# A change to a kernel

A Trainium2 kernel in raw Bass. Each change is traced through the code before it is run; then its result is given, and at the end why.

## The inputs

From the reference program:

~~~python
kernel_name = 'mk_seq_postln_d1_jaxref_r4_318cc2'
_drawn_inputs = setup_inputs
def setup_inputs(seed: int=0):
    np.random.seed(seed)
    _w = jnp.asarray
    def _L0_attn_setup():
        import jax, jax.numpy as jnp
        import numpy as np
        key = jax.random.key(seed)
        ks = jax.random.split(key, 5)
        B, S, D = (1, 1024, 512)
        H, Dh = (16, 128)
        scale = 1.0 / np.sqrt(D).astype(np.float32)
        return {'x': jax.random.normal(ks[0], (B, S, D), dtype=jnp.float32), 'W_K': jax.random.normal(ks[1], (H, Dh, D), dtype=jnp.float32) * scale, 'W_Q': jax.random.normal(ks[2], (H, Dh, D), dtype=jnp.float32) * scale, 'W_V': jax.random.normal(ks[3], (H, Dh, D), dtype=jnp.float32) * scale, 'W_O': jax.random.normal(ks[4], (D, H * Dh), dtype=jnp.float32) * scale}
    _L0_attn_in = _L0_attn_setup()
    def _L0_ffn_setup():
        import jax, jax.numpy as jnp
        import numpy as np
        B, T = (1, 128)
        DIM = 512
        MOE_INTER = 352
        N_EXPERTS = 64
        TOPK = 6
        N_SHARED = 2
        SHARED_INTER = N_SHARED * MOE_INTER
        CAPACITY = 128
        ROUTE_SCALE = 1.0
        key = jax.random.key(seed)
        ks = jax.random.split(key, 8)
        def w(k, shape, fan_in):
            return jax.random.normal(k, shape, jnp.float32) * fan_in ** (-0.5)
        return {'x': jax.random.normal(ks[0], (B, T, DIM), jnp.float32), 'gate_w': w(ks[1], (N_EXPERTS, DIM), DIM), 'w1': w(ks[2], (N_EXPERTS, MOE_INTER, DIM), DIM), 'w2': w(ks[3], (N_EXPERTS, DIM, MOE_INTER), MOE_INTER), 'w3': w(ks[4], (N_EXPERTS, MOE_INTER, DIM), DIM), 'sw1': w(ks[5], (SHARED_INTER, DIM), DIM), 'sw2': w(ks[6], (DIM, SHARED_INTER), SHARED_INTER), 'sw3': w(ks[7], (SHARED_INTER, DIM), DIM)}
    _L0_ffn_in = _L0_ffn_setup()
    _d = {'L0_attn_x': _L0_attn_in['x'], 'L0_attn_W_K': _L0_attn_in['W_K'], 'L0_attn_W_Q': _L0_attn_in['W_Q'], 'L0_attn_W_V': _L0_attn_in['W_V'], 'L0_attn_W_O': _L0_attn_in['W_O'], 'L0_ffn_gate_w': _L0_ffn_in['gate_w'], 'L0_ffn_w1': _L0_ffn_in['w1'], 'L0_ffn_w2': _L0_ffn_in['w2'], 'L0_ffn_w3': _L0_ffn_in['w3'], 'L0_ffn_sw1': _L0_ffn_in['sw1'], 'L0_ffn_sw2': _L0_ffn_in['sw2'], 'L0_ffn_sw3': _L0_ffn_in['sw3']}
    _x0 = _d['L0_attn_x']
    _d['L0_attn_x'] = jax.random.normal(jax.random.fold_in(jax.random.key(seed), 1), (1, 2048, 512), dtype=_x0.dtype)
    del _x0
    return _d
def setup_inputs(seed=0):
    import zlib
    import numpy as np
    out = dict(_drawn_inputs(seed))
    spreads = {}
    factors = {}
    for name, (base, spread) in spreads.items():
        noise = np.random.default_rng([zlib.crc32(name.encode()), seed]).standard_normal(out[name].shape)
        drawn = base * np.exp(spread * noise) if base else spread * noise
        out[name] = jnp.asarray(drawn.astype(out[name].dtype))
    for name, factor in factors.items():
        out[name] = (out[name] * factor).astype(out[name].dtype)
    return out
~~~

## The kernel

This version passes the check below. Parts that the changes do not touch are left out, as marked.

~~~python
from contextlib import ExitStack
import numpy as np
import concourse.bass as bass
from concourse import mybir
P = 128
F32 = mybir.dt.float32
F32R = mybir.dt.float32r
BF16 = mybir.dt.bfloat16
I32 = mybir.dt.int32
U32 = mybir.dt.uint32
ALU = mybir.AluOpType
ACT = mybir.ActivationFunctionType
AX_X = mybir.AxisListType.X
SEQ, DM, HEADS, DH = 2048, 512, 16, 128
EXPERTS, INTER, TOPK, CAPACITY = 64, 352, 6, 128
SHARED_PARTS = 2
EPS = 1e-5
MASKED = -1.0e10
LOG_LEAST = -87.3365
DT = DM // P
CHUNK = 512
CHUNKS = SEQ // CHUNK
RPC = CHUNK // P
TILES = SEQ // P
PAIRS = HEADS // 2
SCALE = float(1.0 / np.sqrt(np.float32(DH)))
INTER_TILES = [(0, 128), (128, 128), (256, 96)]
SLOTS = EXPERTS * CAPACITY
# ... lines 29 to 34 stand in the diff
def split_x(nc, xT, x_parts):
    with ExitStack() as ctx:
        raw = ctx.enter_context(nc.sbuf_tensor("x_raw", [P, CHUNKS, DT * CHUNK], F32))
        hi = ctx.enter_context(nc.sbuf_tensor("x_split_hi", [P, CHUNKS, DT * CHUNK], F32R))
        lo = ctx.enter_context(nc.sbuf_tensor("x_split_lo", [P, CHUNKS, DT * CHUNK], F32R))
        loaded = [ctx.enter_context(nc.semaphore(f"x_loaded{c}")) for c in range(CHUNKS)]
        hi_made = ctx.enter_context(nc.semaphore("x_hi_made"))
        lo_made = ctx.enter_context(nc.semaphore("x_lo_made"))
        stored = ctx.enter_context(nc.semaphore("x_parts_stored"))
        block = ctx.enter_context(nc.Block())
        @block.sync
        def _(sp):
            for c in range(CHUNKS):
                sp.dma_start(raw[:, c], xT[c]).then_inc(loaded[c], 16)
            for c in range(CHUNKS):
                sp.wait_ge(hi_made, c + 1)
                sp.dma_start(x_parts[c, 0], hi[:, c].bitcast(F32)).then_inc(stored, 16)
# ... lines 52 to 66 left out
def attention_plan():
# ... lines 68 to 90 left out
    for u in range(len(units) + 1):
        behind = tiles_of(u - 1) if u else []
        per = -(-len(behind) // RPC)
        norm_at = RPC - 1 if u < len(units) else 1
        for r in range(RPC):
            first, last = between(u, r)
# ... lines 97 to 108 left out
def attention(nc, x_parts, w_qkv, z_dram, gathered_x):
    plan, units = attention_plan()
    BANKS = 4
    TURNS = 3
    jobs = []
    for step in plan:
# ... lines 115 to 133 left out
    rows = [s[1:] for s in plan if s[0] == "row"]
# ... lines 135 to 141 left out
    with ExitStack() as ctx:
        def sb(name, shape, dt):
            return ctx.enter_context(nc.sbuf_tensor(name, shape, dt))
        def ps(name, shape, dt=F32):
            return ctx.enter_context(nc.psum_tensor(name, shape, dt))
        def sem(name):
            return ctx.enter_context(nc.semaphore(name))
# ... lines 149 to 266 left out
            def project(i, job):
                act.wait_ge(job_ready, after(i, n_jobs, job_at[job] + 1))
                nc.scalar.activation(proj_dst(0, job), bank[:, job_at[job] % BANKS], ACT.Copy).then_inc(proj_hi, 1)
# ... lines 270 to 342 left out
            def project(i, job):
                dve.wait_ge(proj_hi, after(i, n_proj, proj_at[job] + 1))
                nc.vector.tensor_tensor(proj_dst(1, job), bank[:, job_at[job] % BANKS],
                                        proj_dst(0, job).bitcast(F32), ALU.subtract).then_inc(proj_lo, 1)
# ... lines 347 to 411 left out
        def _(pe):
# ... lines 413 to 428 left out
            def project(i, job):
                kind, c, m = job
                if job in early:
                    pe.wait_ge(x_in, i * (32 * CHUNKS) + 32 * (CHUNKS + 1))
                    pe.wait_ge(w_split, i * DT + 2 * DT)
                else:
                    pe.wait_ge(x_in, i * (32 * CHUNKS) + 32 * (c + 1))
                dst = take(i, job_at[job])
                if kind == "v":
                    for t in range(2):
                        rows_ = slice((2 * m + t) * P, (2 * m + t + 1) * P)
                        for dt in range(DT):
                            for a, b in PASSES:
                                mark = nc.tensor.matmul(dst[:, t * 2 * DH:(t + 1) * 2 * DH],
                                                        x_sb[:, a, dt, rows_], w_sb[b][:, dt, 4 * DH:],
                                                        start=(dt == 0 and (a, b) == PASSES[0]),
                                                        stop=(dt == DT - 1 and (a, b) == PASSES[-1]))
                else:
                    first = (2 * m + "qk".index(kind)) * DH
                    for dt in range(DT):
                        for a, b in PASSES:
                            mark = nc.tensor.matmul(dst, w_sb[a][:, dt, first:first + DH], x_sb[:, b, dt, :],
                                                    start=(dt == 0 and (a, b) == PASSES[0]),
                                                    stop=(dt == DT - 1 and (a, b) == PASSES[-1]))
                mark.then_inc(job_ready, 1)
            for job in early:
                project(-1, job)
            with pe.Fori(0, PAIRS) as i:
                def scores(h, c, r):
# ... lines 458 to 460 left out
                    for kc in range(c + 1):
                        n = job_at["s", h, c, r, kc]
                        dst = take(i, n)
# ... lines 464 to 472 left out
                def turn(s):
                    _, h, c, j = s
                    n, u = turn_at[s], unit_at[h, c]
                    first = max(0, j - RPC * c)
# ... lines 477 to 483 left out
                def value(s):
                    _, h, c, j = s
                    n = turn_at["turn", h, c, j]
                    first = max(0, j - RPC * c)
# ... lines 488 to 499 left out
                for step in plan:
# ... lines 501 to 508 left out
                    if step[0] == "norm":
                        dst = take(i, job_at[step])
                        pe.wait_ge(diag_done, after(i, n_units, unit_at[step[1:]] + 1))
                        for part in range(2):
                            mark = nc.tensor.matmul(dst, ones[:], diag[part][:].rearrange("p r n -> p (r n)"),
                                                    start=part == 0, stop=part == 1)
                        mark.then_inc(job_ready, 1)
def project_and_route(nc, z_dram, w_o, gate_w, x_rows, x1_dram, x1T_parts, gathered_x, routes):
    slot_of, gate_of = routes
    BIG = 1 << 20
    with ExitStack() as ctx:
        def sb(name, shape, dt=F32):
            return ctx.enter_context(nc.sbuf_tensor(name, shape, dt))
        def ps(name, shape, dt=F32):
# ... lines 523 to 532 stand in the diff
        z_raw = sb("z_raw", [P, 2, HEADS, P])
        z = [sb(f"z_{n}", [P, 2, HEADS, P], F32R) for n in ("hi", "lo")]
        xr = sb("xr", [P, 2, DM])
        y = sb("y", [P, DM])
        x1 = sb("x1", [P, NB, DM])
        x1T = sb("x1T", [P, 2, DT, P])
        xT_part = [sb(f"x1T_{n}", [P, 2, DT, P], F32R) for n in ("hi", "lo")]
        stats = sb("stats", [P, 6])
        mv = sb("mv", [P, 2])
        small = sb("small", [P, 16])
        eps = sb("eps", [P, 1])
# ... lines 544 to 547 left out
        gate = sb("gate", [P, TOPK])
# ... lines 549 to 556 left out
        slot = sb("slot", [P, 2, TOPK], U32)
# ... lines 558 to 570 left out
        waited = sem("waited3")
# ... lines 572 to 584 left out
        rooted = sem("rooted")
# ... lines 586 to 600 left out
        rows_left = sem("rows_left")
        ln_chain = sem("ln_chain3")
        route_chain = sem("route_chain")
        block = ctx.enter_context(nc.Block())
# ... lines 605 to 614 stand in the diff
            nc.gpsimd.memset(before_bf[:], 1.0).then_inc(pool_step, 1)
            nc.gpsimd.iota(iota_i[:], pattern=[[1, EXPERTS]], base=0, channel_multiplier=0).then_inc(pool_const, 1)
            pool.wait_ge(pool_step, 2)
            nc.gpsimd.affine_select(out=ident[:], in_=ident[:], compare_op=ALU.not_equal, fill=1.0,
                                    base=0, pattern=[[-1, P]], channel_multiplier=1).then_inc(pool_const, 1)
            nc.gpsimd.affine_select(out=before_bf[:], in_=before_bf[:], compare_op=ALU.is_gt, fill=0.0,
                                    base=0, pattern=[[1, P]], channel_multiplier=-1).then_inc(pool_const, 1)
            flat = gathered_x.rearrange("e c d -> (e c) d")
            last_slot = nc.gpsimd.to_reg(SLOTS - 1)
            with pool.Fori(0, TILES // NB) as i:
                for k in range(NB):
                    wait_apart(pool, waited, placed, done(i, k))
                    for n in range(TOPK):
                        nc.gpsimd.indirect_dma_start(
                            flat, bass.IndirectOffsetOnAxis(ap=slot[:, k % 2, n:n + 1], axis=0), x1[:, k], None,
                            bounds_check=last_slot, oob_is_err=False).then_inc(moved, 16)
                    pool.wait_ge(moved, done(i, k, 16 * TOPK))
                    pool.sem_inc(rows_left, 1)
# ... lines 633 to 648 left out
            def step(i, k):
                if exists(i, k - 1):
                    t = i * NB + (k - 1)
                    if exists(i, k + 1):
                        sp.wait_ge(out_read, done(i, k - 1))
                        load_x(i, k + 1)
                    sp.wait_ge(x1_ready, done(i, k - 1))
                    sp.dma_start(x1_dram[bass.ds(t * P, P)], x1[:, (k - 1) % NB]).then_inc(x1_stored[(k - 1) % NB], 16)
                if exists(i, k + 2):
                    sp.wait_ge(z_lo, done(i, k))
                    load_z(i, k + 2)
                if exists(i, k - 1):
                    sp.wait_ge(t_split, done(i, k - 1))
                    for part in range(2):
                        sp.dma_start(x1T_parts[bass.ds(t, 1), part].rearrange("a p n -> (a p) n"),
                                     xT_part[part][:, (k - 1) % 2].rearrange("p t n -> p (t n)").bitcast(F32)
                                     ).then_inc(t_stored[(k - 1) % 2], 16)
# ... lines 666 to 703 left out
            def step(i, k):
                if exists(i, k - 1):
                    root(i, k - 1)
                if exists(i, k - 2):
                    exponentials(i, k - 2)
                if exists(i, k + 1):
                    split_z(i, k + 1)
                if exists(i, k - 1):
                    turned(i, k - 1)
# ... lines 713 to 725 left out
        def _(pe):
            def project(i, k, heads):
                if heads[0] == 0:
                    pe.wait_ge(z_lo, done(i, k))
                    if exists(i, k - 2):
                        pe.wait_ge(out_read, done(i, k - 2))
                for h in heads:
                    if isinstance(i, int) and k == 0 and h % GROUP == 0:
                        pe.wait_ge(wo_split, h // GROUP + 1)
                    for m, n in PASSES:
                        mark = nc.tensor.matmul(o_ps[:, k % 2], z[m][:, k % 2, h], wo[n][:, h],
                                                start=h == 0 and (m, n) == PASSES[0],
                                                stop=h == HEADS - 1 and (m, n) == PASSES[-1])
                if heads[-1] == HEADS - 1:
                    mark.then_inc(out_ready, 1)
            def turn(i, k):
                pe.wait_ge(x1_ready, done(i, k))
                if exists(i, k - 1):
                    pe.wait_ge(t_split, done(i, k - 1))
# ... lines 745 to 747 left out
            def counts(i, k):
                pe.wait_ge(chosen_ready, done(i, k))
                if exists(i, k - 1):
                    pe.wait_ge(c_read, done(i, k - 1))
                nc.tensor.matmul(c_ps[:, 0], before_bf[:], chosen_bf[:], start=True, stop=True)
                nc.tensor.matmul(c_ps[:, 1], ones_bf[:], chosen_bf[:], start=True, stop=True).then_inc(c_ready, 1)
            def logits(i, k):
                pe.wait_ge(t_read, done(i, k))
                if exists(i, k - 1):
                    pe.wait_ge(l_read, done(i, k - 1))
                for d in range(DT):
                    mark = nc.tensor.matmul(l_ps[:], x1T[:, k % 2, d], gw[:, d], start=d == 0, stop=d == DT - 1)
# ... lines 760 to 772 stand in the diff
            pe.wait_ge(dve_const, 3)
            pe.wait_ge(gw_in, 16)
            for k in range(NB):
                step(0, k)
            with pe.Fori(0, LOOPS) as i:
                for k in range(NB, 2 * NB):
                    step(i, k)
            for k in range(TILES - NB, TILES + 2):
                step(0, k)
        @block.vector
        def _(dve):
            made = {}
            def chained(sem, i, k, per, start):
                made[sem] = start
                def link(ins, apart=False):
                    made[sem] += 1
                    ins.then_inc(sem, 1)
# ... lines 790 to 794 left out
            def split_wo(g):
                dve.wait_ge(wo_hi, g + 1)
                part = slice(g * GROUP, (g + 1) * GROUP)
# ... lines 798 to 803 left out
            def normalise(i, k):
                link = chained(ln_chain, i, k, LN_STEPS, 0)
                dve.wait_ge(out_ready, done(i, k))
                dve.wait_ge(x_in[k % 2], i * (16 * NB // 2) + 16 * (k // 2 + 1))
                nc.vector.tensor_tensor(y[:], o_ps[:, k % 2], xr[:, k % 2], ALU.add).then_inc(out_read, 1)
                dve.wait_ge(out_read, done(i, k))
                link(nc.vector.bn_stats(stats[:], y[:]), apart=True)
                link(nc.vector.bn_aggr(mv[:], stats[:]))
                link(nc.vector.tensor_scalar(small[:, 1:2], mv[:, 1:2], EPS, None, ALU.add))
                dve.wait_ge(rooted, done(i, k))
                link(nc.vector.reciprocal(small[:, 2:3], small[:, 0:1]))
                newton(nc, link, small)
                assert made[ln_chain] == LN_STEPS, made[ln_chain]
                if exists(i, k - NB):
                    dve.wait_ge(x1_stored[k % NB], i * 16 + 16 * (k // NB))
                    dve.wait_ge(rows_left, done(i, k - NB))
                nc.vector.tensor_scalar(x1[:, k % NB], y[:], mv[:, 0:1], small[:, 2:3], ALU.subtract,
                                        ALU.mult).then_inc(x1_ready, 1)
# ... lines 822 to 854 left out
            def places(i, k):
# ... lines 856 to 877 left out
            def step(i, k):
                if exists(i, k - 1):
                    normalise(i, k - 1)
                if exists(i, k - 2):
                    choose(i, k - 2)
                if exists(i, k + 1):
                    split_z(i, k + 1)
                if exists(i, k - 2):
                    gates(i, k - 2)
                if exists(i, k - 1):
                    split_x1T(i, k - 1)
                if exists(i, k - 2):
                    places(i, k - 2)
# ... lines 891 to 903 left out
            with dve.Fori(0, LOOPS) as i:
                for k in range(NB, 2 * NB):
                    step(i, k)
            for k in range(TILES - NB, TILES + 2):
                step(0, k)
def newton(nc, step, s):
    step(nc.vector.tensor_tensor(s[:, 6:7], s[:, 2:3], s[:, 2:3], ALU.mult))
    step(nc.vector.scalar_tensor_tensor(s[:, 7:8], s[:, 6:7], -0.5, s[:, 1:2], ALU.mult, ALU.mult))
# ... lines 912 to 918 stand in the diff
        def ps(name, shape, dt=F32):
            return ctx.enter_context(nc.psum_tensor(name, shape, dt))
        def sem(name):
            return ctx.enter_context(nc.semaphore(name))
        BODIES = 8
        NE = EXPERTS // BODIES
        NS = TILES * SHARED_PARTS // BODIES
        UNITS = [("s", u // 3) if u % 3 == 2 else ("e", 2 * (u // 3) + u % 3) for u in range(NE + NS)]
        NU = len(UNITS)
        unit_of = {unit: u for u, unit in enumerate(UNITS)}
        PIECES = [(2 * INTER, P)] * DT + [(DM, rows) for _, rows in INTER_TILES]
# ... lines 930 to 960 left out
        ys_sb = sb("ys_sb", [P, 2, DM])
# ... lines 962 to 965 left out
        ys_ps = ps("ys_ps", [P, DM])
# ... lines 967 to 974 left out
        NT = len(tjobs)
# ... lines 976 to 987 left out
        t_hi = sem("t4_hi")
        t_lo = sem("t4_lo")
        up_ready = sem("up_ready")
        silu_ready = sem("silu_ready")
# ... lines 992 to 997 stand in the diff
        block = ctx.enter_context(nc.Block())
        def job_before(n):
            return n == 0
        def dst_of(part, n, p, up, down):
            cols, rows = PIECES[p]
            return up[part][:, n, p, :] if p < DT else down[part][0:rows, n, p - DT, :]
        def weights(up_src, down_src, p):
            cols, rows = PIECES[p]
            if p < DT:
                return up_src[:, :, p, :].rearrange("a p n -> (a p) n")
            first = INTER_TILES[p - DT][0]
            return down_src[:, first:first + rows, :].rearrange("a p n -> (a p) n")
        def raw_of(buffer, slot, p):
            cols, rows = PIECES[p]
            return buffer[0:rows, slot, 0:cols]
        @block.gpsimd
        def _(pool):
            nc.gpsimd.memset(ident[:], 0.0).then_inc(pool_step, 1)
            pool.wait_ge(pool_step, 1)
            nc.gpsimd.affine_select(out=ident[:], in_=ident[:], compare_op=ALU.not_equal, fill=1.0,
                                    base=0, pattern=[[-1, P]], channel_multiplier=1).then_inc(pool_const, 1)
# ... lines 1019 to 1025 left out
        def _(sp):
# ... lines 1027 to 1032 left out
            def load_rows(i, u):
                n = UNITS[u][1]
                back = t_at["x", unit_of["e", (n - 2) % NE]] - (NT if n < 2 else 0)
                sp.wait_ge(t_ready, after(i, NT, back + 1))
# ... lines 1037 to 1040 left out
            with sp.Fori(0, BODIES) as i:
                load_rows(i, 0)
                for u, (kind, n) in enumerate(UNITS):
                    if u + 1 < NU and UNITS[u + 1][0] == "e":
                        load_rows(i, u + 1)
                    if kind == "s" and n % 2 == 0:
                        s = n // 2
                        back = unit_of["s", (2 * s - 3) % NS] - (NU if s < 2 else 0)
                        sp.wait_ge(up_ready, after(i, NU, back + 1))
                        for part in range(2):
# ... lines 1051 to 1056 stand in the diff
                        load_piece((i * NE + piece[0]) % EXPERTS if piece[0] >= NE else i * NE + piece[0], q)
            for slot in range(SLOTS_RAW):
                sp.wait_ge(raw_in[slot], PER_SLOT * (BODIES + 1))
        @block.scalar
# ... lines 1061 to 1067 stand in the diff
            def split_piece(i, q):
                n, p = pieces[q]
                back = unit_of["e", (n - 2) % NE] - (NU if n < 2 else 0)
                act.wait_ge(up_ready if p < DT else down_ready, after(i, NU, back + 1))
                act.wait_ge(raw_in[q % SLOTS_RAW], after(i, PER_SLOT, 16 * (q // SLOTS_RAW) + 16))
                nc.scalar.activation(dst_of(0, n % 2, p, up_w, down_w), raw_of(raw, q % SLOTS_RAW, p),
                                     ACT.Copy).then_inc(w_hi, 1)
            def split_shared(k):
                half, p = k // NP, k % NP
                act.wait_ge(s_in[k % 2], 16 * (k // 2) + 16)
                nc.scalar.activation(dst_of(0, half, p, s_up, s_down), raw_of(s_raw, k % 2, p),
                                     ACT.Copy).then_inc(s_hi, 1)
            def turned(i, job):
# ... lines 1081 to 1083 left out
                if job[0] == "x":
                    e = UNITS[u][1]
                    back = unit_of["e", (e - 2) % NE] - (NU if e < 2 else 0)
                    act.wait_ge(up_ready, after(i, NU, back + 1))
                    nc.scalar.activation(eT[0][:, e % 2], t_ps[:, n % 2], ACT.Copy).then_inc(t_hi, 1)
                else:
                    v = (u - 2) - (NU if job_before(n) else 0)
                    act.wait_ge(down_ready, after(i, NU, v + 1))
                    nc.scalar.activation(hT[0][:, u % 2, 0:2 * P], t_ps[:, n % 2, 0:2 * P], ACT.Copy)
                    nc.scalar.activation(hT[0][0:96, u % 2, 2 * P:3 * P], t_ps[0:96, n % 2, 2 * P:3 * P],
                                         ACT.Copy).then_inc(t_hi, 1)
            def result(i, u, wrapped):
# ... lines 1096 to 1103 stand in the diff
                    act.wait_ge(y_read, after(i, NE, n + 1 - (NE if wrapped else 0)))
                    e = i * NE + (n - (NE if wrapped else 0))
                    act.dma_start(y_dram[bass.ds(e, 1)].rearrange("a p n -> (a p) n"), y_sb[:, n % 2]
# ... lines 1107 to 1118 stand in the diff
                        turned(i, ("h", (u - 1) % NU))
                    if u == 0 and kind == "e":
                        turned(i, ("x", 0))
                    if not (first and u < 2):
                        result(i, (u - 2) % NU, u < 2)
                    mine = [pieces.index(piece) for piece in pieces_of_step[u]]
                    for q in mine[:3]:
                        split_piece(i, q)
                    act.wait_ge(up_ready, after(i, NU, u + 1))
                    act.wait_ge(h_ready, after(i, NU, u - 1))
                    nc.scalar.activation(act_sb[:, u % 2], h_ps[:, u % 2, 0, 0:INTER], ACT.Silu).then_inc(silu_ready, 1)
                    if u + 1 < NU and UNITS[u + 1][0] == "e":
                        turned(i, ("x", u + 1))
                    for q in mine[3:]:
                        split_piece(i, q)
                    if first:
                        for k in shared_of_step.get(u, ()):
                            split_shared(k)
# ... lines 1137 to 1139 left out
            with act.Fori(1, BODIES) as i:
                body(i, False)
            turned(BODIES, ("h", NU - 1))
            result(BODIES, NU - 2, True)
            result(BODIES, NU - 1, True)
            for n in range(2):
                act.wait_ge(y_stored[n], (16 * NE // 2) * (BODIES + 1))
                act.wait_ge(ys_stored[n], (16 * NS // 4) * (BODIES + 1))
        @block.vector
        def _(dve):
# ... lines 1150 to 1155 stand in the diff
                nc.vector.tensor_tensor(dst_of(1, n % 2, p, up_w, down_w), raw_of(raw, q % SLOTS_RAW, p),
                                        dst_of(0, n % 2, p, up_w, down_w).bitcast(F32),
                                        ALU.subtract).then_inc(w_lo, 1)
            def split_shared(k):
                half, p = k // NP, k % NP
                dve.wait_ge(s_hi, k + 1)
                nc.vector.tensor_tensor(dst_of(1, half, p, s_up, s_down), raw_of(s_raw, k % 2, p),
                                        dst_of(0, half, p, s_up, s_down).bitcast(F32),
                                        ALU.subtract).then_inc(s_lo, 1)
            def turned(i, job):
# ... lines 1166 to 1168 left out
                if job[0] == "x":
                    e = UNITS[u][1]
                    nc.vector.tensor_tensor(eT[1][:, e % 2], t_ps[:, n % 2], eT[0][:, e % 2].bitcast(F32),
                                            ALU.subtract).then_inc(t_lo, 1)
                else:
                    nc.vector.tensor_tensor(hT[1][:, u % 2, 0:2 * P], t_ps[:, n % 2, 0:2 * P],
                                            hT[0][:, u % 2, 0:2 * P].bitcast(F32), ALU.subtract)
                    nc.vector.tensor_tensor(hT[1][0:96, u % 2, 2 * P:3 * P], t_ps[0:96, n % 2, 2 * P:3 * P],
                                            hT[0][0:96, u % 2, 2 * P:3 * P].bitcast(F32),
                                            ALU.subtract).then_inc(t_lo, 1)
            def body(i, first):
                for u, (kind, n) in enumerate(UNITS):
                    if not (first and u == 0):
# ... lines 1182 to 1187 stand in the diff
                    dve.wait_ge(silu_ready, i * NU + (u + 1))
                    job = t_at["h", (u - 2) % NU]
                    if u >= 2:
                        dve.wait_ge(t_ready, after(i, NT, job + 1))
                    elif u == 1:
                        dve.wait_ge(t_ready, after(i, NT, 1))
                    else:
                        dve.wait_ge(t_ready, after(i, NT, t_at["h", NU - 2] + 1 - NT))
                    nc.vector.tensor_tensor(h_sb[:, u % 2], act_sb[:, u % 2], h_ps[:, u % 2, 1, 0:INTER],
                                            ALU.mult).then_inc(h_ready, 1)
# ... lines 1198 to 1201 left out
                    if first:
                        for k in shared_of_step.get(u, ()):
                            split_shared(k)
            for q in EARLY:
                split_piece(-1, q)
            body(0, True)
# ... lines 1208 to 1213 stand in the diff
            pe.sem_inc(up_ready, NU)
            pe.sem_inc(down_ready, NU)
            pe.wait_ge(pool_const, 1)
            def turn(i, job):
# ... lines 1218 to 1220 left out
                if job[0] == "x":
                    e = UNITS[u][1]
# ... lines 1223 to 1226 left out
                else:
                    pe.wait_ge(h_ready, after(i, NU, u + 1 - (NU if job_before(n) else 0)))
# ... lines 1229 to 1232 left out
            def up(i, u, first_body):
                kind, n = UNITS[u]
# ... lines 1235 to 1255 left out
            def down(i, u, wrapped, first_body=False):
                kind, n = UNITS[u]
                pe.wait_ge(t_lo, after(i, NT, t_at["h", u]))
                if kind == "e":
                    pe.wait_ge(y_read, after(i, NE, n - (NE if wrapped else 0)))
                    pe.wait_ge(w_lo, after(i, NQ, piece_at(n, NP - 1) + 1 - (NQ if wrapped else 0)))
                    dst, rhs, opens, closes = y_ps, [down_w[m][:, n % 2] for m in range(2)], True, True
                else:
# ... lines 1264 to 1267 left out
                    dst, rhs, opens, closes = ys_ps, [s_down[m][:, n % 2] for m in range(2)], n % 2 == 0, n % 2 == 1
# ... lines 1269 to 1274 left out
                mark.then_inc(down_ready, 1)
            def body(i, first):
                for u, (kind, n) in enumerate(UNITS):
                    if not (first and u == 0):
                        turn(i, ("h", (u - 1) % NU))
                    if u == 0 and kind == "e":
                        turn(i, ("x", 0))
                    up(i, u, first)
                    if u + 1 < NU and UNITS[u + 1][0] == "e":
                        turn(i, ("x", u + 1))
                    if not (first and u == 0):
                        down(i, (u - 1) % NU, u == 0, first)
            body(0, True)
            with pe.Fori(1, BODIES) as i:
# ... lines 1289 to 1409 stand in the diff
    x_parts = dram("x_parts", [CHUNKS, 2, P, DT * CHUNK])
    z_dram = dram("z_dram", [TILES, P, HEADS, P])
    gathered_x = dram("gathered_x", [EXPERTS, CAPACITY, DM])
# ... lines 1413 to 1419 stand in the diff
    ):
# ... lines 1421 to 1428 stand in the diff
        return a["L0_attn_x"].reshape(SEQ, DM)
    if name == "xT":
        return a["L0_attn_x"].reshape(CHUNKS, CHUNK, DT, P).transpose(0, 3, 2, 1).reshape(CHUNKS, P, DT * CHUNK)
    if name == "w_qkv":
        qk = np.stack([a["L0_attn_W_Q"], a["L0_attn_W_K"]], 1).reshape(PAIRS, 4 * DH, DM)
        v = a["L0_attn_W_V"].reshape(PAIRS, 2 * DH, DM)
# ... lines 1435 to 1464 left out
~~~

## The check

Each version is built for the chip and then run in the instruction-level simulator with its race detector on. The run must end, and the outputs must be finite and agree with the reference within bounds. A version can fail by a data race, a semaphore race, a deadlock, NaN or inf, wrong values, a read of memory that it has not written, or a refusal by the build. The simulator fills memory that was never written with NaN and refuses most reads of bytes that still belong to an earlier tile.

## Change 1, to the kernel above

~~~diff
--- before.py
+++ after.py
@@ -29,6 +29,11 @@
 PASSES = ((0, 0), (0, 1), (1, 0))
 def after(i, per, k):
     return i * per + (per + k)
+NB = 4
+def done(i, k, per=1, n=None):
+    return i * (NB * per) + (k * per + (per if n is None else n))
+def exists(i, k):
+    return not isinstance(i, int) or 0 <= k < TILES
 def wait_apart(eng, waited, sem, value):
     eng.wait_ge(sem, value)
     eng.sem_inc(waited, 1)
@@ -523,10 +528,9 @@
             return ctx.enter_context(nc.psum_tensor(name, shape, dt))
         def sem(name):
             return ctx.enter_context(nc.semaphore(name))
-        NB = 4
         LOOPS = TILES // NB - 2
         GROUP = 4
-        LATE = 12
+        LATE = (12, 14)
         wo_raw = sb("wo_raw", [P, HEADS, DM])
         wo = [sb(f"wo_{n}", [P, HEADS, DM], F32R) for n in ("hi", "lo")]
         gw = sb("gw", [P, DT, EXPERTS])
@@ -605,10 +609,6 @@
         LN_STEPS = 9
         CHOOSE_STEPS, GATE_STEPS = 6, 4
         ROUTE_STEPS = CHOOSE_STEPS + GATE_STEPS + 5
-        def done(i, k, per=1, n=None):
-            return i * (NB * per) + (k * per + (per if n is None else n))
-        def exists(i, k):
-            return not isinstance(i, int) or 0 <= k < TILES
         @block.gpsimd
         def _(pool):
             nc.gpsimd.memset(ident[:], 0.0).then_inc(pool_step, 1)
@@ -760,13 +760,15 @@
                 mark.then_inc(l_ready, 1)
             def step(i, k):
                 if exists(i, k):
-                    project(i, k, range(0, LATE))
+                    project(i, k, range(0, LATE[0]))
                 if exists(i, k - 1):
                     turn(i, k - 1)
+                if exists(i, k):
+                    project(i, k, range(LATE[0], LATE[1]))
                 if exists(i, k - 2):
                     counts(i, k - 2)
                 if exists(i, k):
-                    project(i, k, range(LATE, HEADS))
+                    project(i, k, range(LATE[1], HEADS))
                 if exists(i, k - 1):
                     logits(i, k - 1)
             pe.wait_ge(pool_const, 3)
@@ -912,7 +914,7 @@
     step(nc.vector.tensor_scalar(s[:, 8:9], s[:, 7:8], 1.5, None, ALU.add))
     step(nc.vector.tensor_tensor(s[:, 9:10], s[:, 8:9], s[:, 2:3], ALU.mult))
     step(nc.vector.tensor_copy(s[:, 2:3], s[:, 9:10]))
-def experts(nc, gathered_x, x1T_parts, w13, w2, s13, s2, y_dram, shared_dram):
+def experts(nc, gathered_x, x1_dram, x1T_parts, w13, w2, s13, s2, y_dram, base_dram):
     with ExitStack() as ctx:
         def sb(name, shape, dt=F32):
             return ctx.enter_context(nc.sbuf_tensor(name, shape, dt))
@@ -992,6 +994,7 @@
         h_ready = sem("h_ready")
         down_ready = sem("down_ready")
         y_read = sem("y_read")
+        x1_loaded = [sem(f"x1_loaded{n}") for n in range(2)]
         ys_read = sem("ys_read")
         y_stored = [sem(f"y_stored{n}") for n in range(2)]
         ys_stored = [sem(f"ys_stored{n}") for n in range(2)]
@@ -1051,6 +1054,9 @@
                             sp.dma_start(sT[:, s % 2, part].bitcast(F32),
                                          x1T_parts[bass.ds(i * (NS // 2) + s, 1), part].rearrange("a p n -> (a p) n")
                                          ).then_inc(sT_loaded[s % 2], 16)
+                        sp.wait_ge(ys_stored[s % 2], after(i, 16 * NS // 4, 16 * (s // 2)))
+                        t = i * (NS // 2) + s
+                        sp.dma_start(ys_sb[:, s % 2], x1_dram[bass.ds(t * P, P)]).then_inc(x1_loaded[s % 2], 16)
                     for piece in pieces_of_step[u]:
                         q = pieces.index(piece)
                         sp.wait_ge(w_lo, after(i, NQ, q - SLOTS_RAW + 1))
@@ -1061,7 +1067,6 @@
         def _(act):
             act.sem_inc(w_hi, NQ - len(EARLY))
             act.sem_inc(y_read, NE)
-            act.sem_inc(ys_read, NS // 2)
             for n in range(2):
                 act.sem_inc(y_stored[n], 16 * NE // 2)
                 act.sem_inc(ys_stored[n], 16 * NS // 4)
@@ -1096,8 +1101,8 @@
                 kind, n = UNITS[u]
                 if kind == "s" and n % 2 == 0:
                     return
-                act.wait_ge(down_ready, after(i, NU, u + 1 - (NU if wrapped else 0)))
                 if kind == "e":
+                    act.wait_ge(down_ready, after(i, NU, u + 1 - (NU if wrapped else 0)))
                     per = 16 * NE // 2
                     act.wait_ge(y_stored[n % 2], after(i, per, 16 * (n // 2) - (per if wrapped else 0)))
                     nc.scalar.activation(y_sb[:, n % 2], y_ps[:], ACT.Copy).then_inc(y_read, 1)
@@ -1107,12 +1112,9 @@
                                   ).then_inc(y_stored[n % 2], 16)
                 else:
                     s = n // 2
-                    per = 16 * NS // 4
-                    act.wait_ge(ys_stored[s % 2], after(i, per, 16 * (s // 2) - (per if wrapped else 0)))
-                    nc.scalar.activation(ys_sb[:, s % 2], ys_ps[:], ACT.Copy).then_inc(ys_read, 1)
                     act.wait_ge(ys_read, after(i, NS // 2, s + 1 - (NS // 2 if wrapped else 0)))
                     t = i * (NS // 2) + (s - (NS // 2 if wrapped else 0))
-                    act.dma_start(shared_dram[bass.ds(t * P, P)], ys_sb[:, s % 2]).then_inc(ys_stored[s % 2], 16)
+                    act.dma_start(base_dram[bass.ds(t * P, P)], ys_sb[:, s % 2]).then_inc(ys_stored[s % 2], 16)
             def body(i, first):
                 for u, (kind, n) in enumerate(UNITS):
                     if not (first and u == 0):
@@ -1150,6 +1152,17 @@
             dve.sem_inc(w_lo, NQ - len(EARLY))
             dve.sem_inc(t_lo, NT)
             dve.sem_inc(h_ready, NU)
+            dve.sem_inc(ys_read, NS // 2)
+            def shared_result(i, u, wrapped):
+                kind, n = UNITS[u]
+                if kind == "e" or n % 2 == 0:
+                    return
+                s = n // 2
+                per = 16 * NS // 4
+                back = per if wrapped else 0
+                dve.wait_ge(down_ready, after(i, NU, u + 1 - (NU if wrapped else 0)))
+                dve.wait_ge(x1_loaded[s % 2], i * per + (16 * (s // 2) + 16 - back))
+                nc.vector.tensor_tensor(ys_sb[:, s % 2], ys_ps[:], ys_sb[:, s % 2], ALU.add).then_inc(ys_read, 1)
             def split_piece(i, q):
                 n, p = pieces[q]
                 dve.wait_ge(w_hi, after(i, NQ, q + 1))
@@ -1182,6 +1195,8 @@
                         turned(i, ("h", (u - 1) % NU))
                     if u == 0 and kind == "e":
                         turned(i, ("x", 0))
+                    if not (first and u < 2):
+                        shared_result(i, (u - 2) % NU, u < 2)
                     mine = [pieces.index(piece) for piece in pieces_of_step[u]]
                     for q in mine[:3]:
                         split_piece(i, q)
@@ -1208,6 +1223,7 @@
             with dve.Fori(1, BODIES) as i:
                 body(i, False)
             turned(BODIES, ("h", NU - 1))
+            shared_result(BODIES, NU - 1, True)
         @block.tensor
         def _(pe):
             pe.sem_inc(t_ready, NT + 1)
@@ -1289,121 +1305,172 @@
                 body(i, False)
             turn(BODIES, ("h", NU - 1))
             down(BODIES, NU - 1, True)
-def combine(nc, y_dram, shared_dram, x1_dram, out_rows, routes):
+def combine(nc, y_dram, base_dram, out_rows, routes):
     slot_of, gate_of = routes
     with ExitStack() as ctx:
         def sb(name, shape, dt=F32):
             return ctx.enter_context(nc.sbuf_tensor(name, shape, dt))
         def sem(name):
             return ctx.enter_context(nc.semaphore(name))
-        NB = 2
-        STEPS = TOPK + 10
+        LOOPS = TILES // NB - 2
+        LN_STEPS = 9
         rows = sb("rows", [P, NB, TOPK, DM])
-        shared = sb("shared", [P, NB, DM])
-        x1 = sb("x1c", [P, NB, DM])
-        acc = sb("acc", [P, 2, DM])
-        y = sb("yc", [P, NB, DM])
+        base = sb("base", [P, NB, DM])
+        acc = sb("acc", [P, 2, 2, DM])
+        centred = sb("centred", [P, DM])
+        y = sb("yc", [P, 2, DM])
         slot = sb("slotc", [P, NB, TOPK], U32)
         gate = sb("gatec", [P, NB, TOPK])
         stats = sb("statsc", [P, 6])
-        mv = sb("mvc", [P, 2])
-        small = sb("smallc", [P, 16])
+        mv = sb("mvc", [P, 2, 2])
+        neg_mean = sb("neg_meanc", [P, 2])
+        var = sb("varc", [P, 2])
+        root = sb("rootc", [P, 2])
+        guess = sb("guessc", [P, 2])
+        newton_part = sb("newton_partc", [P, 3])
+        inverse = sb("inversec", [P, 2])
         eps = sb("epsc", [P, 1])
         waited = sem("waited5")
         cleared = sem("cleared")
         slots_ready = sem("slots_ready")
         gathered = [sem(f"gathered{n}") for n in range(NB)]
         loaded = [sem(f"loaded{n}") for n in range(NB)]
-        summed = sem("summed")
-        chain = sem("chain5")
+        sum_chain = sem("sum_chain")
+        ln_chain = sem("ln_chain5")
         rooted = sem("rooted5")
+        centred_ready = sem("centred_ready")
         y_ready = sem("y_ready")
-        stored = [sem(f"stored{n}") for n in range(NB)]
+        stored = [sem(f"stored{n}") for n in range(2)]
         block = ctx.enter_context(nc.Block())
         @block.gpsimd
         def _(pool):
             flat = y_dram.rearrange("e c d -> (e c) d")
             last_slot = nc.gpsimd.to_reg(SLOTS - 1)
-            pool.wait_ge(cleared, 1)
-            with pool.Fori(0, TILES // NB) as i:
-                for b in range(NB):
-                    pool.wait_ge(summed, after(i, NB, b - 1))
-                    wait_apart(pool, waited, slots_ready, i * NB + (b + 1))
-                    for k in range(TOPK):
-                        nc.gpsimd.indirect_dma_start(
-                            rows[:, b, k], None, flat, bass.IndirectOffsetOnAxis(ap=slot[:, b, k:k + 1], axis=0),
-                            bounds_check=last_slot, oob_is_err=False).then_inc(gathered[b], 16)
+            pool.wait_ge(cleared, NB + 1)
+            def gather(i, k):
+                if exists(i, k - NB):
+                    pool.wait_ge(sum_chain, done(i, k - NB, TOPK))
+                wait_apart(pool, waited, slots_ready, done(i, k))
+                for n in range(TOPK):
+                    nc.gpsimd.indirect_dma_start(
+                        rows[:, k % NB, n], None, flat,
+                        bass.IndirectOffsetOnAxis(ap=slot[:, k % NB, n:n + 1], axis=0),
+                        bounds_check=last_slot, oob_is_err=False).then_inc(gathered[k % NB], 16)
+            for k in range(NB):
+                gather(0, k)
+            with pool.Fori(0, TILES // NB - 1) as i:
+                for k in range(NB, 2 * NB):
+                    gather(i, k)
         @block.sync
         def _(sp):
-            with sp.Fori(0, TILES // NB) as i:
-                for b in range(NB):
-                    t = i * NB + b
-                    sp.wait_ge(summed, after(i, NB, b - 1))
-                    sp.dma_start(shared[:, b], shared_dram[bass.ds(t * P, P)]).then_inc(loaded[b], 16)
-                    sp.dma_start(x1[:, b], x1_dram[bass.ds(t * P, P)]).then_inc(loaded[b], 16)
+            def load(i, k):
+                if exists(i, k - NB):
+                    sp.wait_ge(sum_chain, done(i, k - NB, TOPK))
+                sp.dma_start(base[:, k % NB], base_dram[bass.ds((i * NB + k) * P, P)]).then_inc(loaded[k % NB], 16)
+            for k in range(NB):
+                load(0, k)
+            with sp.Fori(0, TILES // NB - 1) as i:
+                for k in range(NB, 2 * NB):
+                    load(i, k)
         @block.scalar
         def _(act):
-            for b in range(NB):
-                act.sem_inc(stored[b], 16)
-            with act.Fori(0, TILES // NB) as i:
-                for b in range(NB):
-                    t = i * NB + b
-                    act.wait_ge(chain, i * (NB * STEPS) + (b * STEPS + TOPK + 4))
-                    nc.scalar.activation(small[:, 0:1], mv[:, 1:2], ACT.Sqrt, bias=eps[:]).then_inc(rooted, 1)
-                    act.wait_ge(y_ready, i * NB + (b + 1))
-                    act.dma_start(out_rows[bass.ds(t * P, P)], y[:, b]).then_inc(stored[b], 16)
-            for b in range(NB):
-                act.wait_ge(stored[b], 16 * TILES // NB + 16)
+            act.wait_ge(cleared, NB + 1)
+            def step(i, k):
+                t = i * NB + k
+                b = k % 2
+                act.wait_ge(ln_chain, done(i, k, LN_STEPS, 2))
+                nc.scalar.activation(root[:, b:b + 1], mv[:, b, 1:2], ACT.Sqrt, bias=eps[:]).then_inc(rooted, 1)
+                act.wait_ge(ln_chain, done(i, k, LN_STEPS, 4))
+                nc.scalar.activation(centred[:], acc[:, b, (TOPK - 1) % 2], ACT.Identity,
+                                     bias=neg_mean[:, b:b + 1]).then_inc(centred_ready, 1)
+                act.wait_ge(ln_chain, done(i, k, LN_STEPS))
+                act.wait_ge(centred_ready, done(i, k))
+                if exists(i, k - 2):
+                    act.wait_ge(stored[b], i * (16 * NB // 2) + 16 * (k // 2))
+                nc.scalar.activation(y[:, b], centred[:], ACT.Copy, scale=inverse[:, b:b + 1]).then_inc(y_ready, 1)
+                act.wait_ge(y_ready, done(i, k))
+                act.dma_start(out_rows[bass.ds(t * P, P)], y[:, b]).then_inc(stored[b], 16)
+            for k in range(NB):
+                step(0, k)
+            with act.Fori(0, TILES // NB - 1) as i:
+                for k in range(NB, 2 * NB):
+                    step(i, k)
+            for n in range(2):
+                act.wait_ge(stored[n], 16 * TILES // 2)
         @block.vector
         def _(dve):
-            done = [0, 0]
-            def step(ins, waited=None):
-                done[0] += 1
-                ins.then_inc(chain, 1)
-                if waited:
-                    wait_apart(dve, waited, chain, done[1] * (NB * STEPS) + done[0])
+            nc.vector.memset(eps[:], EPS).then_inc(cleared, 1)
+            for n in range(NB):
+                nc.vector.memset(rows[:, n], 0.0).then_inc(cleared, 1)
+            def places(i, k):
+                t = i * NB + k
+                nc.vector.tensor_copy(gate[:, k % NB], gate_of[:, bass.ds(t, 1)].rearrange("p a k -> p (a k)"))
+                nc.vector.tensor_copy(slot[:, k % NB], slot_of[:, bass.ds(t, 1)].rearrange("p a k -> p (a k)")
+                                      ).then_inc(slots_ready, 1)
+            def add(i, k, n):
+                dst = acc[:, k % 2, n % 2]
+                if n == 0:
+                    dve.wait_ge(slots_ready, done(i, k))
+                    dve.wait_ge(loaded[k % NB], i * 16 + 16 * (k // NB + 1))
+                    dve.wait_ge(gathered[k % NB], i * (16 * TOPK) + 16 * TOPK * (k // NB + 1))
+                    if exists(i, k - 2):
+                        dve.wait_ge(y_ready, done(i, k - 2))
+                    before = base[:, k % NB]
                 else:
-                    dve.wait_ge(chain, done[1] * (NB * STEPS) + done[0])
-            nc.vector.memset(eps[:], EPS)
-            nc.vector.memset(rows[:], 0.0).then_inc(cleared, 1)
-            dve.sem_inc(summed, NB)
-            dve.wait_ge(cleared, 1)
-            def places(i, b):
-                nc.vector.tensor_copy(gate[:, b], gate_of[:, bass.ds(i * NB + b, 1)].rearrange("p a k -> p (a k)"))
-                nc.vector.tensor_copy(slot[:, b], slot_of[:, bass.ds(i * NB + b, 1)].rearrange("p a k -> p (a k)")
-                                      ).then_inc(slots_ready, 1)
-            def body(i, last):
-                done[:] = [0, i]
-                for b in range(NB):
-                    dve.wait_ge(slots_ready, i * NB + (b + 1))
-                    dve.wait_ge(loaded[b], i * 32 + 32)
-                    step(nc.vector.tensor_tensor(acc[:, 1], shared[:, b], x1[:, b], ALU.add))
-                    dve.wait_ge(gathered[b], i * (16 * TOPK) + 16 * TOPK)
-                    for k in range(TOPK):
-                        ins = nc.vector.scalar_tensor_tensor(acc[:, k % 2], rows[:, b, k], gate[:, b, k:k + 1],
-                                                             acc[:, (k + 1) % 2], ALU.mult, ALU.add)
-                        step(ins)
-                    a = acc[:, (TOPK - 1) % 2]
-                    nc.vector.bn_stats(stats[:], a).then_inc(summed, 1)
-                    if not last:
-                        places(i + 1, b)
-                    wait_apart(dve, waited, summed, after(i, NB, b + 1))
-                    step(nc.vector.bn_aggr(mv[:], stats[:]))
-                    step(nc.vector.tensor_scalar(small[:, 1:2], mv[:, 1:2], EPS, None, ALU.add))
-                    step(nc.vector.tensor_copy(small[:, 10:11], small[:, 1:2]))
-                    dve.wait_ge(rooted, i * NB + (b + 1))
-                    step(nc.vector.reciprocal(small[:, 2:3], small[:, 0:1]))
-                    newton(nc, step, small)
-                    dve.wait_ge(stored[b], after(i, 16, 0))
-                    nc.vector.tensor_scalar(y[:, b], a, mv[:, 0:1], small[:, 2:3], ALU.subtract,
-                                            ALU.mult).then_inc(y_ready, 1)
-                    dve.wait_ge(y_ready, i * NB + (b + 1))
-                    assert done[0] == STEPS * (b + 1), done
-            places(0, 0)
-            places(0, 1)
-            with dve.Fori(0, TILES // NB - 1) as i:
-                body(i, False)
-            body(TILES // NB - 1, True)
+                    dve.wait_ge(sum_chain, done(i, k, TOPK, n))
+                    before = acc[:, k % 2, (n - 1) % 2]
+                nc.vector.scalar_tensor_tensor(dst, rows[:, k % NB, n], gate[:, k % NB, n:n + 1], before,
+                                               ALU.mult, ALU.add).then_inc(sum_chain, 1)
+            def normalise(i, k, part):
+                b = k % 2
+                def after_step(n):
+                    dve.wait_ge(ln_chain, done(i, k, LN_STEPS, n))
+                if part == 0:
+                    wait_apart(dve, waited, sum_chain, done(i, k, TOPK))
+                    nc.vector.bn_stats(stats[:], acc[:, b, (TOPK - 1) % 2]).then_inc(ln_chain, 1)
+                if part == 1:
+                    wait_apart(dve, waited, ln_chain, done(i, k, LN_STEPS, 1))
+                    nc.vector.bn_aggr(mv[:, b], stats[:]).then_inc(ln_chain, 1)
+                if part == 2:
+                    after_step(2)
+                    nc.vector.tensor_scalar(neg_mean[:, b:b + 1], mv[:, b, 0:1], -1.0, None, ALU.mult
+                                            ).then_inc(ln_chain, 1)
+                    nc.vector.tensor_scalar(var[:, b:b + 1], mv[:, b, 1:2], EPS, None, ALU.add
+                                            ).then_inc(ln_chain, 1)
+                if part == 3:
+                    dve.wait_ge(rooted, done(i, k))
+                    nc.vector.reciprocal(guess[:, b:b + 1], root[:, b:b + 1]).then_inc(ln_chain, 1)
+                    after_step(5)
+                    nc.vector.tensor_tensor(newton_part[:, 0:1], guess[:, b:b + 1], guess[:, b:b + 1], ALU.mult
+                                            ).then_inc(ln_chain, 1)
+                if part == 4:
+                    after_step(6)
+                    nc.vector.scalar_tensor_tensor(newton_part[:, 1:2], newton_part[:, 0:1], -0.5, var[:, b:b + 1],
+                                                   ALU.mult, ALU.mult).then_inc(ln_chain, 1)
+                    after_step(7)
+                    nc.vector.tensor_scalar(newton_part[:, 2:3], newton_part[:, 1:2], 1.5, None, ALU.add
+                                            ).then_inc(ln_chain, 1)
+                if part == 5:
+                    after_step(8)
+                    nc.vector.tensor_tensor(inverse[:, b:b + 1], newton_part[:, 2:3], guess[:, b:b + 1], ALU.mult
+                                            ).then_inc(ln_chain, 1)
+            def step(i, k):
+                for n in range(TOPK):
+                    if exists(i, k):
+                        add(i, k, n)
+                    if exists(i, k - 1):
+                        normalise(i, k - 1, n)
+                    if n == 0 and exists(i, k - 1) and exists(i, k + NB - 1):
+                        places(i, k + NB - 1)
+            for k in range(NB):
+                places(0, k)
+            for k in range(NB):
+                step(0, k)
+            with dve.Fori(0, LOOPS) as i:
+                for k in range(NB, 2 * NB):
+                    step(i, k)
+            for k in range(TILES - NB, TILES + 1):
+                step(0, k)
 def post_ln_layer(nc, xT, x_rows, w_qkv, w_o, gate_w, w13, w2, s13, s2, out):
     def dram(name, shape):
         return nc.dram_tensor(name, shape, F32, kind="Internal").ap()
@@ -1413,7 +1480,7 @@
     x1_dram = dram("x1_dram", [SEQ, DM])
     x1T_parts = dram("x1T_parts", [TILES, 2, P, DT * P])
     y_dram = dram("y_dram", [EXPERTS, CAPACITY, DM])
-    shared_dram = dram("shared_dram", [SEQ, DM])
+    base_dram = dram("base_dram", [SEQ, DM])
     with (
         nc.sbuf_tensor("slot_of", [P, TILES, TOPK], U32) as slot_of,
         nc.sbuf_tensor("gate_of", [P, TILES, TOPK], F32) as gate_of,
@@ -1421,8 +1488,8 @@
         split_x(nc, xT, x_parts)
         attention(nc, x_parts, w_qkv, z_dram, gathered_x)
         project_and_route(nc, z_dram, w_o, gate_w, x_rows, x1_dram, x1T_parts, gathered_x, (slot_of, gate_of))
-        experts(nc, gathered_x, x1T_parts, w13, w2, s13, s2, y_dram, shared_dram)
-        combine(nc, y_dram, shared_dram, x1_dram, out, (slot_of, gate_of))
+        experts(nc, gathered_x, x1_dram, x1T_parts, w13, w2, s13, s2, y_dram, base_dram)
+        combine(nc, y_dram, base_dram, out, (slot_of, gate_of))
 def lay_out(name, a, np):
     a = {k: np.asarray(v) for k, v in a.items()}
     if name == "x_rows":
~~~

### Trace

1. The diff in order:
- `NB = 4`, `done` and `exists` move to module level.
- `LATE = (12, 14)` makes three `project` calls per PE step.
- `experts` gains `x1_dram`, `x1_loaded[2]` and an SP load of x1 into `ys_sb[:, s % 2]`.
- ACT loses its `ys_ps` copy, its `down_ready` wait for shared units and its `ys_read` preset. DVE gains `shared_result` and the preset.
- `combine` is rewritten: `rows` and `base` have 4 slots, `acc` is [2][2], and `mv`, `neg_mean`, `var`, `root`, `guess`, `inverse` and `y` are paired. New semaphores are `sum_chain`, `ln_chain5` and `centred_ready`.
- `shared_dram` becomes `base_dram`.

2. Names. `project_and_route` used NB=4 before, so its arithmetic is unchanged. `combine` no longer binds its own `done` list, so `done(i, k, per, n)` is the module function. SEQ/P gives TILES=16 and LOOPS=2.

3. PE split. Heads run 0..11, 12..13, 14..15. `start` is at h=0, `stop` at h=15, and `heads[-1] == HEADS - 1` holds only for the last call, so `out_ready` gets one increment per tile. `wo_split` is tested at h=0,4,8,12, all inside the ranges. Can `turn` or `counts` break the open `o_ps` group? `o_ps[:, k % 2]` is a 2 KiB bank, and `c_ps` and the turn output are other tensors; a `first_mm` clears only its own bank. Two heads now precede `counts`, and they need `z_lo`, `out_read` and `wo_split`, already waited for wherever `counts` runs. No new cycle.

4. Experts units: NE=8, NS=4, NU=12; shared units at u=2,5,8,11. SP loads x1 at u=2 (s=0) and u=8 (s=1). DVE and ACT finish s=0 at step 7 (unit 5), and s=1 at step 1 of the next body (unit 11) or in the epilogue.

5. `ys_stored` on SP: `after(i, 16, 0)` = 16i+16. i=0: the preset 16. i=1, s=0: 32, the preset plus body 0's store. i=7: 128, preset plus seven stores. Body i's store needs body i's load, so nothing later can meet the wait. That store follows `ys_read`, hence the DVE add too.

6. `x1_loaded` on DVE has no preset. s=0 waits 16i+16. s=1, wrapped, waits 16i+(16-16)=16i, the previous body's load; the epilogue waits 128, eight loads. All match the 16 per DMA needed for landed data.

7. `ys_read`: DVE presets 2. ACT for s=0, i=0 waits `after(0,2,1)`=3, the first add. Wrapped s=1, i=1: 2+2+2-2=4, the second. The removed ACT `down_ready` wait for shared units is carried by DVE's own `down_ready` wait ahead of `ys_read`. PE's wait on `ys_read` is in omitted lines; the count sequence it sees is the same.

8. Deadlock in experts? DVE step 7 waits for `down(i,5)`, issued in PE step 6; DVE has already passed `turned(("h",6))`, whose PE turn is issued later, in step 7. At step 1 it waits for `down(i,11)` from PE step 0, which needs `t_lo` made in DVE's step 0. ACT step 7 waits for DVE's add, and from ACT itself DVE's step 7 needs before it only the earlier `turned`. SP at u=8 waits for ACT step 1 and at u=2 for ACT's previous step 7; both precede what SP still owes. No cycle appears.

9. Operands: `tensor_tensor(ys_sb, ys_ps, ys_sb, ALU.add)` has one PSUM input, fp32, with the output exactly over in1. Legal on VectorE. Is `x1_dram` complete before experts reads it? Its `x1_stored` semaphores are scoped to `project_and_route`, and the passing combine already read it, so the completion wait can only be there; those final lines are omitted.

10. Combine coverage. `places`: prologue 0..3, then step k places k+3 for k=1..12, giving 4..15. Gather and load: 0..3, then Fori(0,3) with k=4..7 gives 4..15. DVE steps: 0..3, 4..11, 12..16; step 16 only normalises tile 15. ACT covers 0..15.

11. Slot reuse. `gather(k)` and `load(k)` wait `sum_chain` = 6(k-3), all six adds of tile k-4: k=4 needs 6, tile 15 needs 72. `places(k+3)` overwrites slot (k-1)%4 for gate and slot. Is tile k-1 finished with it? `normalise(k-1, 0)` just waited `sum_chain` 6k, and `add(k-1,0)` had waited `gathered`. Closed.

12. Counts. `gathered` is 96 per tile per slot: k=4 waits 192, k=12 waits 384; loop i=1,k=4 (tile 8) waits 96+192=288, the third use. `loaded` likewise gives 16, 32, 48, 64. Only one tile is in flight per semaphore.

13. Adds. n=0 reads base and writes `acc[b,0]`; n≥1 waits 6k+n, covering the producer and the last reader of its destination. n=5 ends in `acc[b,1]`, which is `(TOPK - 1) % 2`. For overwriting acc at tile k, `y_ready` k-1 means ACT finished tile k-2, including `centred`; `bn_stats` of k-2 was waited in its part 1.

14. LN chain: stats 1, aggr 2, neg_mean 3, var 4, reciprocal 5, square 6, scaled 7, plus 1.5 8, inverse 9 = LN_STEPS. Each consumer waits for its producer: aggr 1, part 2 2, square 5, scaled 6, then 7 and 8. Does op 8 of tile k overwrite `newton_part[2]` under op 9 of k-1? Part 1 waited 9k+1, which includes it. `stats` reuse is covered by the previous `after_step(8)`.

15. ACT: root waits 2, centred waits 4, y waits 9 plus `centred_ready`. `centred` is single; y of k-1 was waited through `y_ready` before the store. Paired `mv`, `neg_mean` and `inverse` are rewritten for k after DVE's `y_ready` wait for k-2. `stored[b]`: tile 2 waits 16, tile 4 waits 32, i=1,k=4 waits 32+32=64 (four stores); final 128. Identity with a pointer bias and Copy with a pointer scale: ScalarE takes [128,1] operands for both; the Trainium skill states no exclusion for Copy.

16. Combine cycles? DVE `add(k,0)` waits for y(k-2), whose inverse was issued in step k-1. `rooted` for k-1 needs ACT past y(k-2), also issued earlier. Pool's gather k needs `places(k)` from step k-3. These all point back.

17. Initial data and sense: pool waits `cleared` 5, one eps memset and four rows memsets, before gathers that may skip out-of-range rows. ACT waits 5 before eps. Later stale rows are finite as before. The formula is (acc-mean)*guess*(1.5-0.5*var*guess²), the old one. Combine buffers are about 70 KiB per partition: rows 48, base 8, acc 8, y 4, centred 2.

18. Weighing: no fault found. The riskiest new access is the in-place `ys_sb` add between an SP load and an ACT store, closed by `dve.wait_ge(x1_loaded[s % 2], ...)` and `sp.wait_ge(ys_stored[s % 2], ...)`. Residual doubt lies in Copy with a pointer scale at the builder and in omitted waits. A pass is expected.

Verdict before the run: it passes the check (chance of passing: 90 in 100).

### Result

The version passed the check.

## Why change 1 passed

A near version failed with a data race:

~~~text
RaceCondition: Single-core race (core 0)
WRITE(gatec) without proper synchronization with prior op READ(gatec) which is DVE instruction #4157, but this WRITE is only synchronized with DVE instructions through #4156.
[cut]
~~~

From that version to this one:

~~~diff
--- before.py
+++ after.py
@@ -1456,6 +1456,4 @@
                                             ).then_inc(ln_chain, 1)
             def step(i, k):
-                if exists(i, k + NB - 1) and not (isinstance(i, int) and k == 0):
-                    places(i, k + NB - 1)
                 for n in range(TOPK):
                     if exists(i, k):
@@ -1463,4 +1461,6 @@
                     if exists(i, k - 1):
                         normalise(i, k - 1, n)
+                    if n == 0 and exists(i, k - 1) and exists(i, k + NB - 1):
+                        places(i, k + NB - 1)
             for k in range(NB):
                 places(0, k)
~~~

The tightest reuse is the 4-slot `gate` in `combine`. At step k, `places(i, k + NB - 1)` writes slot (k+3)%4, which is (k-1)%4, the slot that tile k-1's six adds read.

The wait before add n=5 of tile k-1 is `dve.wait_ge(sum_chain, done(i, k, TOPK, n))`, value 6(k-1)+5. It covers only adds 0 to 4. In this version `places` follows `normalise(i, k - 1, 0)`, whose `wait_apart(dve, waited, sum_chain, done(i, k, TOPK))` waits for 6k and so covers add 5.

The near version called `places` at the top of `step`, before that wait. Its message fits: the WRITE of `gatec` was synchronized with DVE instructions only through #4156, while the READ was #4157. That READ is likely tile k-1's last add.

The rule comes from the message: DVE program order does not count as synchronization between a read and a later write of the same bytes, so a wait or an explicit drain must cover the read. `slot` is safe in both orders, since `add(k-1, 0)` waited for all six gathers. Coverage is also unchanged: steps 1 to 12 place tiles 4 to 15.

The trace in hindsight. Step 11 decided it: it names the `gate` slot (k-1)%4 and closes it with the wait for `sum_chain` 6k in `normalise(k-1, 0)`, the very wait that the near version's `places` preceded. Step 18 ranks the in-place `ys_sb` add as riskiest, but the only failure shown is at the `gate` reuse. Steps 7 and 9 rest partly on left-out lines, PE's `ys_read` wait and the final `x1_stored` waits. Step 15 closes the Copy with a pointer scale on the absence of an exclusion. The result settles all three for the build and the simulator; a chip was not run.

To carry over. When a refill of a ring slot moves within a software-pipelined Vector loop, check that a semaphore wait issued before the refill counts the slot's last reader, since a chain's wait before its last link covers only the links before it.
